# A change to a kernel

A Trainium2 kernel in raw Bass. Each change is traced through the code before it is run; then its result is given, and at the end why.

## The kernel

This version passes the check below.

~~~python
from contextlib import ExitStack
import concourse.bass as bass
from concourse import mybir
F32 = mybir.dt.float32
F32R = mybir.dt.float32r
I32 = mybir.dt.int32
ALU = mybir.AluOpType
ACT = mybir.ActivationFunctionType
AX = mybir.AxisListType
P = 128
BANK = 512
HALVES = 2
PASSES = ((0, 4), (4, 8))
TURN_BANKS = 2
TURN_SLOTS = 3
PIECE_PAIRS = 20
RAW_SLOTS = 3
PRODUCT_SLOTS = 10
FOLDED = 16
SCALAR_PAIRS = 4
X_SLOTS = 3
W_SEMAPHORES = 12
COLD = (9, 3)
GATHER_AHEAD = (0, 4)
VECTOR_SPLITS = 8
class Unit:
    def __init__(self, p, m, tile, tiles, i0, i1):
        self.p, self.m, self.tile, self.tiles, self.i0, self.i1 = p, m, tile, tiles, i0, i1
        self.pairs = tiles * (i1 - i0)
        self.how = "vector"
        self.halvings = 1
class Task:
    def __init__(self, kind, p, n, c0, c1, k0=0, k1=None):
        self.kind, self.p, self.n, self.c0, self.c1 = kind, p, n, c0, c1
        self.k0, self.k1 = k0, k1
class Plan:
    ENGINES = ("sync", "gpsimd", "scalar", "vector", "tensor")
    SIGNAL = 100.0
    def __init__(self, F, D, B, KT, N1, N2):
        self.F, self.D, self.NB = F, D, B // P // HALVES
        assert PASSES[-1][1] == B // P
        per_bank = BANK // D
        self.units, self.pieces, self.tasks = [], [], []
        self.first_half = sum(t1 <= self.NB for _, t1 in PASSES)
        self.stages = [(p, m) for p in range(len(PASSES)) for m in range(1, F)]
        self.of_stage = []
        for p, m in self.stages:
            first = len(self.units)
            if m <= per_bank + 1:
                cuts = [0, m] if m <= per_bank else [0, m // 2, m]
                for t in range(*PASSES[p], TURN_BANKS):
                    self.units += [Unit(p, m, t, TURN_BANKS, a, b) for a, b in zip(cuts, cuts[1:])]
            else:
                parts = -(-m // (TURN_BANKS * per_bank))
                cuts = [m * k // parts for k in range(parts + 1)]
                if cuts[1] in (per_bank, per_bank + 1):
                    cuts[1] = m - per_bank - 2
                for t in range(*PASSES[p]):
                    self.units += [Unit(p, m, t, 1, a, b) for a, b in zip(cuts, cuts[1:])]
            self.of_stage.append(range(first, len(self.units)))
        self.stage_of = [s for s, span in enumerate(self.of_stage) for _ in span]
        for m in range(1, F):
            self.pieces += [(m, a, min(a + PIECE_PAIRS, m)) for a in range(0, m, PIECE_PAIRS)]
        for p in range(HALVES):
            width = B // HALVES
            w = width if p == HALVES - 1 else width // 2
            halves = range(0, width, w)
            cut = 0
            if p == HALVES - 1:
                cut = (F - 2) * (F - 3) // 2 // P
                self.tasks += [Task("zt", p, k, 0, width) for k in range(cut)]
                self.tasks += [Task("h1_part", p, n, 0, width, 0, cut) for n in range(N1)]
            self.tasks += [Task("zt", p, k, 0, width) for k in range(cut, KT)]
            self.tasks += [Task("h1", p, n, c, c + w, cut, KT) for c in halves for n in range(N1)]
            self.tasks += [Task("h2", p, n, c, c + w) for c in halves for n in range(N2)]
            self.tasks += [Task("y", p, 0, c, c + w) for c in halves]
        half, self.place = F - 1, {}
        low, at = half, half
        for m in range(1, F):
            if at + m > low + half or m > half // 2:
                low = half - low
                at = low
            self.place[m] = at
            at += m
        self.low_by, self.out_by = {}, {}
        self.turns, self.folds = [], []
        self.order = {e: [] for e in self.ENGINES}
        self.rehearse()
    def x_on_vector(self, s):
        return s < VECTOR_SPLITS
    def w_at(self, m):
        return self.place[m]
    def overwritten(self, s):
        m = self.stages[s][1]
        mine, found = set(range(self.w_at(m), self.w_at(m) + m)), []
        for k in range(s - 1, -1, -1):
            n = self.stages[k][1]
            theirs = mine & set(range(self.w_at(n), self.w_at(n) + n))
            if theirs:
                found.append(k)
                mine -= theirs
            if not mine:
                break
        return found
    def pieces_of(self, m):
        return [q for q, piece in enumerate(self.pieces) if piece[0] == m]
    def zt_needs(self, task):
        return [u for u, unit in enumerate(self.units)
                if unit.tile // self.NB == task.p and unit.m * (unit.m - 1) // 2 < (task.n + 1) * P]
    def tiles_of(self, p):
        return PASSES[p][1] - PASSES[p][0]
    def reader(self, turn):
        kind, n = turn
        return {"unit": ("product", n), "transpose": ("x_low", n), "mlp": ("mlp_out", n)}[kind]
    def rehearse(self):
        F, D, NB = self.F, self.D, self.NB
        units, pieces, stages, tasks = self.units, self.pieces, self.stages, self.tasks
        done = {}
        now = 0.0
        busy = {e: 0.0 for e in self.ENGINES}
        busy["gpsimd"] = 3500.0
        work = {"scalar": 0.0, "tensor": 0.0, "gpsimd": 0.0}
        todo = {k: 0 for k in ("load", "w_high", "x_high", "transpose", "unit", "product", "x_low",
                               "x_cut", "twin", "store", "fetch", "mlp")}
        todo["fetch"] = F - 1
        gathers = [(p, f, t) for p in range(len(PASSES)) for f in (1, 0, *range(2, F)) for t in range(*PASSES[p])]
        sums = {"scalar": [], "tensor": [], "gpsimd": []}
        finishes, lows, outs = [], [], []
        open_fold = []
        dma_free = [3000.0]
        summing = []
        late_loads = ["w1"]
        def have(*steps):
            return all(done.get(step, 1e12) <= now for step in steps)
        def cols(u):
            return units[u].pairs * D
        def units_done(s, kind="unit"):
            return s < 0 or have((kind, self.of_stage[s][-1]))
        def summed(u):
            return u < 0 or have(("sum", u, 0) if units[u].how == "scalar" else ("finish", u))
        def turn_free():
            return len(self.turns) < TURN_SLOTS or have(self.reader(self.turns[-TURN_SLOTS]))
        def lag(u):
            return todo["product"] - u
        def stage_now():
            return self.stage_of[min(todo["product"], len(units) - 1)]
        def dma(issue, *durations):
            for k, duration in enumerate(durations):
                dma_free[0] = max(dma_free[0], now + (k + 1) * issue + 650) + duration
            return issue * len(durations), dma_free[0] + 930 - now
        def sync():
            s = todo["twin"]
            if s < len(stages) and have(("gather", *stages[s])) and (s < X_SLOTS or have(("transpose", s - X_SLOTS))):
                return ("twin", s), *dma(650, *[182 * self.tiles_of(stages[s][0])] * 2)
            q = todo["load"]
            if q < len(pieces) and (q < RAW_SLOTS or have(("w_low", q - RAW_SLOTS))):
                return ("load", q), *dma(475, max(360, 1.42 * (pieces[q][2] - pieces[q][1]) * D))
            m = todo["store"] + 1
            if m < F and all(have(("w_low", q)) for q in self.pieces_of(m)):
                return ("store", m), *dma(475, 1.42 * m * D)
            s = todo["fetch"]
            if s < len(stages) and units_done(max(self.overwritten(s))) and have(("store", stages[s][1])) \
                    and have(*[("store", k + 1) for k in self.overwritten(s) if k < F - 1]):
                return ("fetch", s), *dma(475, 1.42 * stages[s][1] * D)
            if late_loads and units_done(self.first_half * (F - 1) + 9, "product"):
                return ("w1", 0), 4000, 8000
            return None
        def halving(u):
            return (2.34 - 2.34 / 2 ** units[u].halvings) * cols(u) + 30 * units[u].halvings
        def gpsimd():
            if gathers:
                p, f, _ = gathers[0]
                if p == 0 or stage_now() >= p * (F - 1) + f - GATHER_AHEAD[p]:
                    return ("gather", *gathers[0]), 1040, 2800
            ready = [u for u in sums["gpsimd"] if have(("product", u))]
            if ready and (lag(ready[0]) > T["lag_pool"] or not lows):
                u = ready[0]
                return ("sum", u, 0), halving(u), None
            for q in lows:
                if have(("w_high", q)):
                    return ("w_low", q), 2.36 * (pieces[q][2] - pieces[q][1]) * D + 20, None
            if ready:
                return ("sum", ready[0], 0), halving(ready[0]), None
            if gathers:
                return ("gather", *gathers[0]), 1040, 2800
            return None
        def scalar():
            s = todo["x_high"]
            if s < len(stages) and have(("transpose", s)) and units_done(s - X_SLOTS):
                return ("x_high", s), 0.83 * self.tiles_of(stages[s][0]) * P + 60, None
            s = todo["x_low"]
            if s < len(stages) and not self.x_on_vector(s) and have(("x_cut", s)):
                return ("x_low", s), 0.83 * self.tiles_of(stages[s][0]) * P + 60, None
            q = todo["w_high"]
            if q < len(pieces) and have(("load", q)):
                m = pieces[q][0]
                if all(units_done(k) and have(("store", k + 1)) for k in self.overwritten(m - 1)):
                    return ("w_high", q), 0.83 * (pieces[q][2] - pieces[q][1]) * D + 100, None
            for t in outs:
                if have(("mlp", t)):
                    return ("mlp_out", t), 500, None
            ready = [u for u in sums["scalar"] if have(("product", u))]
            if ready and not summing:
                summing.append(units[ready[0]].pairs)
            if ready:
                n = min(SCALAR_PAIRS, summing[0])
                return ("sum", ready[0], summing[0] - n), 240 * n, None
            return None
        def vector():
            s = todo["x_low"]
            if s < len(stages) and self.x_on_vector(s) and have(("x_high", s)):
                return ("x_low", s), self.tiles_of(stages[s][0]) * P / 0.96 + 70, None
            u = todo["product"]
            s = stage_now()
            for q in lows:
                if have(("w_high", q)) and (pieces[q][0] - 1 <= s or u + T["low_units"] >= self.of_stage[s][-1]
                                            or (pieces[q][0] < T["low_busy"])):
                    return ("w_low", q), (pieces[q][2] - pieces[q][1]) * D / 0.96 + 70, None
            ready = [f for f in finishes if have(("product", f)) and (
                units[f].how == "vector" or have(("sum", f, 1 if units[f].how == "tensor" else 0)))]
            left = {"vector": 1, "tensor": FOLDED / D}
            def finish(f):
                return ("finish", f), cols(f) * left.get(units[f].how, 0.5 ** units[f].halvings) / 0.96 + 70, None
            if ready and (lag(ready[0]) > T["lag_fin"] or units[ready[0]].how == "tensor"):
                return finish(ready[0])
            if u < len(units) and have(("unit", u)) and summed(u - PRODUCT_SLOTS) and \
                    have(*[("gather", units[u].p, f) for f in range(units[u].m)]):
                return ("product", u), cols(u) / 0.96 + 70, None
            if ready:
                return finish(ready[0])
            for t in outs:
                if have(("mlp", t)) and busy["scalar"] > now + 600:
                    return ("mlp_out", t), 600, None
            return None
        def cold(stage):
            return 2 if stage[1] <= COLD[stage[0]] else 1
        def unit_cost(u):
            unit = units[u]
            banks = unit.tiles * -(-(unit.i1 - unit.i0) * D // BANK)
            return max(cols(u) * 0.842, banks * 108) * cold((unit.p, unit.m))
        def tensor():
            s = todo["transpose"]
            if s < len(stages) and have(("twin", s)) and turn_free() and units_done(s - X_SLOTS) \
                    and stage_now() >= s - X_SLOTS:
                return ("transpose", s), 110 * NB * cold(stages[s]), 110 * NB * cold(stages[s]) + 100
            s = todo["x_cut"] = max(todo["x_cut"], VECTOR_SPLITS)
            if s < len(stages) and have(("x_high", s)):
                return ("x_cut", s), 54 * self.tiles_of(stages[s][0]), 54 * self.tiles_of(stages[s][0]) + 200
            u = todo["unit"]
            unit_ok = False
            if u < len(units):
                s = self.stage_of[u]
                p, m = stages[s]
                operands = [("w_low", q) for q in self.pieces_of(m)] if p == 0 else [("fetch", s)]
                unit_ok = turn_free() and have(("x_low", s), *operands)
            folds = open_fold or [f for f in sums["tensor"] if have(("product", f))][:1]
            fold_ok = folds and (open_fold or len(self.folds) < 2 or have(("finish", self.folds[-2])))
            ahead = u - todo["product"]
            if fold_ok and (not unit_ok or ahead >= T["ahead"] or lag(folds[0]) > T["lag_fold"]):
                half = 1 if open_fold else 0
                return ("sum", folds[0], half), cols(folds[0]) * 0.834 + 20, cols(folds[0]) * 0.834 + 200
            if unit_ok and (ahead < T["ahead"] or todo["mlp"] >= len(tasks)):
                return ("unit", u), unit_cost(u), unit_cost(u) + 100
            t = todo["mlp"]
            if t < len(tasks) and turn_free():
                task = tasks[t]
                needs = {"zt": (), "h1_part": ("zt",), "h1": ("zt", "h1_part"), "h2": ("h1",), "y": ("h2",)}
                before = [("mlp_out", k) for k in range(t)
                          if tasks[k].p == task.p and tasks[k].kind in needs[task.kind]]
                if task.kind == "zt":
                    mine = self.zt_needs(task)
                    ok = todo["product"] > max(mine) and all(summed(v) for v in mine) and have(("w1", 0))
                    before += [("mlp_out", k) for k in range(t) if tasks[k].p < task.p]
                else:
                    ok = True
                n = {"zt": 0.85, "h2": 6.8, "y": 3.4}.get(task.kind) or 1.69 * (task.k1 - task.k0 + (task.k0 > 0))
                n *= task.c1 - task.c0
                if ok and have(*before):
                    return ("mlp", t), n, n + 200
            if unit_ok:
                return ("unit", u), unit_cost(u), unit_cost(u) + 100
            return None
        def assign(u):
            unit = units[u]
            if unit.p == 0 and unit.m <= T["vec0"] or unit.p == 1 and unit.m <= T["vec1"]:
                return "vector"
            spare = {"scalar": busy["scalar"] - now + work["scalar"],
                     "tensor": 2.6 * work["tensor"],
                     "gpsimd": max(busy["gpsimd"] - now, 0) + work["gpsimd"]}
            cost = {"scalar": 240 * unit.pairs, "tensor": 1.67 * cols(u), "gpsimd": 1.17 * cols(u)}
            if gathers and (gathers[0][0] == 0):
                spare["gpsimd"] = 1e9
            horizon = SUM_HORIZON[unit.p]
            late = {e: (max(spare[e], 0) + cost[e]) / horizon[e] for e in spare}
            best = min(late, key=late.get)
            if best == "gpsimd" and max(spare[best], 0) + 1.5 * cost[best] < T["deep"]:
                unit.halvings = 2
            return best if late[best] < 1 else "vector"
        pick = {"sync": sync, "gpsimd": gpsimd, "scalar": scalar, "vector": vector, "tensor": tensor}
        events = []
        while True:
            for e in self.ENGINES:
                if busy[e] > now:
                    continue
                found = pick[e]()
                if found is None:
                    continue
                step, cost, latency = found
                busy[e] = now + cost
                ready = now + (latency or cost) + self.SIGNAL
                done[step] = ready
                events += [busy[e], ready]
                self.order[e].append(step)
                kind, n = step[:2]
                if kind in todo:
                    todo[kind] += 1
                if kind in ("unit", "transpose", "mlp"):
                    self.turns.append((kind, n))
                if kind == "w_high":
                    lows.append(n)
                elif kind == "w_low":
                    lows.remove(n)
                    self.low_by[n] = e
                elif kind == "mlp":
                    outs.append(n)
                elif kind == "mlp_out":
                    outs.remove(n)
                    self.out_by[n] = e
                elif kind == "gather":
                    gathers.remove(step[1:])
                    done[step[:3]] = ready
                elif kind == "w1":
                    late_loads.clear()
                elif kind == "product":
                    how = units[n].how = assign(n)
                    if how != "scalar":
                        finishes.append(n)
                    if how != "vector":
                        sums[how].append(n)
                        work[how] += {"scalar": 240 * units[n].pairs, "tensor": 1.67 * cols(n),
                                      "gpsimd": halving(n)}[how]
                elif kind == "finish":
                    finishes.remove(n)
                elif kind == "sum":
                    how = units[n].how
                    work[how] -= cost
                    if how == "tensor" and step[2] == 0:
                        open_fold.append(n)
                        self.folds.append(n)
                    elif how == "scalar" and step[2]:
                        summing[0] = step[2]
                    else:
                        summing.clear() if how == "scalar" else None
                        open_fold.clear() if how == "tensor" else None
                        sums[how].remove(n)
            events = sorted({t for t in events if t > now})
            if not events:
                break
            now = events[0]
        self.end = now
        self.done = done
        assert todo["mlp"] == len(tasks) and not outs, "the rehearsal got stuck"
SUM_HORIZON = ({"scalar": 8000, "tensor": 2000, "gpsimd": 3000},
               {"scalar": 12000, "tensor": 2000, "gpsimd": 6000})
T = dict(deep=2000, lag_pool=6, lag_fold=8, lag_fin=5, low_units=2, low_busy=16, ahead=2, vec0=9, vec1=9)
def build(nc, tables, ids, dense, weights, eye, w1, b1, w2, b2, w3, scratch, out):
    B, F = ids.shape
    D = tables[0].shape[1]
    TILES = B // P
    NB = TILES // HALVES
    WIDTH = NB * P
    PAIRS = F * (F - 1) // 2
    H1, H2 = w2.shape
    K1 = w1.shape[0]
    KT = -(-K1 // P)
    N1, N2 = H1 // P, H2 // P
    assert WIDTH == BANK
    plan = Plan(F, D, B, KT, N1, N2)
    units, pieces, of_stage, stages, tasks = plan.units, plan.pieces, plan.of_stage, plan.stages, plan.tasks
    base = [m * (m - 1) // 2 for m in range(F + 1)]
    with ExitStack() as ctx:
        def sb(name, shape, dt=F32):
            return ctx.enter_context(nc.sbuf_tensor(name, shape, dt))
        def ps(name, shape):
            return ctx.enter_context(nc.psum_tensor(name, shape, F32))
        def sem(name):
            return ctx.enter_context(nc.semaphore(name))
        idx = sb("idx", [P, TILES, F], I32)
        emb = sb("emb", [P, TILES, F * D])
        ident = sb("ident", [P, P])
        minus_ident = sb("minus_ident", [P, P], F32R)
        raw = sb("raw", [P, RAW_SLOTS, PIECE_PAIRS * D])
        wsplit = sb("wsplit", [P, 2 * (F - 1) * D], F32R)
        twin = sb("twin", [P, X_SLOTS, NB, 2, D])
        xsplit = sb("xsplit", [P, X_SLOTS, 2, WIDTH], F32R)
        prod = sb("prod", [P, PRODUCT_SLOTS, TURN_BANKS * BANK])
        z = sb("z", [P, TILES, K1])
        w3_sb = sb("w3_sb", [P, N2])
        b1_sb = sb("b1_sb", [P, N1])
        b2_sb = sb("b2_sb", [P, N2])
        assert N1 * H2 + B <= RAW_SLOTS * PIECE_PAIRS * D
        spare = raw.rearrange("p s c -> p (s c)")
        w2_sb = spare[:, 0:N1 * H2].rearrange("p (k n) -> p k n", k=N1)
        y_sb = spare[0:1, N1 * H2:N1 * H2 + B]
        free = emb[:, 0:NB, :].rearrange("p t c -> p (t c)")
        at = [0, KT * H1, KT * (H1 + WIDTH), KT * (H1 + WIDTH) + N1 * WIDTH,
              KT * (H1 + WIDTH) + (N1 + N2) * WIDTH]
        assert at[-1] <= NB * F * D
        w1_sb = free[:, at[0]:at[1]].rearrange("p (k n) -> p k n", k=KT)
        zt = free[:, at[1]:at[2]].rearrange("p (k b) -> p k b", k=KT)
        h1t = free[:, at[2]:at[3]].rearrange("p (k b) -> p k b", k=N1)
        h2t = free[:, at[3]:at[4]].rearrange("p (k b) -> p k b", k=N2)
        uacc = ps("uacc", [P, TURN_SLOTS, TURN_BANKS, BANK])
        fold = ps("fold", [P, 2, BANK])
        idx_loaded = sem("idx_loaded")
        ident_loaded = sem("ident_loaded")
        mlp_loaded = sem("mlp_loaded")
        gathered = [[sem(f"gathered{p}_{m}") for m in range(F)] for p in range(len(PASSES))]
        raw_loaded = [sem(f"raw_loaded{s}") for s in range(RAW_SLOTS)]
        twin_copied = [sem(f"twin_copied{s}") for s in range(X_SLOTS)]
        w_stored = [sem(f"w_stored{s}") for s in range(W_SEMAPHORES)]
        w_fetched = [sem(f"w_fetched{s}") for s in range(W_SEMAPHORES)]
        w_high_done = sem("w_high_done")
        w_low_by = {"vector": sem("w_low_by_vector"), "gpsimd": sem("w_low_by_gpsimd")}
        x_transposed = sem("x_transposed")
        minus_ready = sem("minus_ready")
        x_high_done = sem("x_high_done")
        x_cut = sem("x_cut")
        x_low_done = sem("x_low_done")
        u_ready = sem("u_ready")
        prod_ready = sem("prod_ready")
        halved = sem("halved")
        folded = sem("folded")
        z_by_vector = sem("z_by_vector")
        z_by_scalar = sem("z_by_scalar")
        mlp_acc = sem("mlp_acc")
        mlp_out_by = {"scalar": sem("mlp_out_by_scalar"), "vector": sem("mlp_out_by_vector")}
        out_stored = sem("out_stored")
        def count(steps):
            return {step[1]: k + 1 for k, step in enumerate(steps)}
        order = plan.order
        finish_count = count([step for step in order["vector"] if step[0] == "finish"])
        sum_count, low_count, out_count = {}, {}, {}
        for e in ("gpsimd", "scalar", "vector", "tensor"):
            sum_count |= count([step for step in order[e] if step[0] == "sum" and step[2] == (e == "tensor")])
            low_count |= count([step for step in order[e] if step[0] == "w_low"])
            out_count |= count([step for step in order[e] if step[0] == "mlp_out"])
        halved_count, halvings = {}, 0
        for step in order["gpsimd"]:
            if step[0] == "sum":
                halvings += units[step[1]].halvings
                halved_count[step[1]] = halvings
        turns = plan.turns
        turn_of = {turn: t for t, turn in enumerate(turns)}
        folds = plan.folds
        def wait_low(eng, q):
            eng.wait_ge(w_low_by[plan.low_by[q]], low_count[q])
        def wait_lows(eng, m):
            for q in plan.pieces_of(m):
                wait_low(eng, q)
        def wait_stored(eng, m):
            eng.wait_ge(w_stored[m % W_SEMAPHORES], 16 * len(range(m, 0, -W_SEMAPHORES)))
        def w_of(m, a, b):
            return slice((plan.w_at(m) + a) * D, (plan.w_at(m) + b) * D)
        def wait_task(eng, t):
            eng.wait_ge(mlp_out_by[plan.out_by[t]], out_count[t])
        def wait_summed(eng, u):
            if units[u].how == "scalar":
                eng.wait_ge(z_by_scalar, sum_count[u])
            else:
                eng.wait_ge(z_by_vector, finish_count[u])
        def wait_z(eng, task):
            mine = plan.zt_needs(task)
            eng.wait_ge(z_by_vector, max(finish_count[u] for u in mine if u in finish_count))
            eng.wait_ge(z_by_scalar, max(sum_count[u] for u in mine if units[u].how == "scalar"))
        def z_of(unit):
            c = base[unit.m] + unit.i0
            return z[:, unit.tile:unit.tile + unit.tiles, c:c + unit.i1 - unit.i0]
        def product_of(u):
            return prod[:, u % PRODUCT_SLOTS, 0:units[u].pairs * D]
        def acc(kind, n):
            return uacc[:, turn_of[kind, n] % TURN_SLOTS, :, :]
        def split_low(eng, q):
            m, a, b = pieces[q]
            eng.wait_ge(w_high_done, q + 1)
            w = wsplit[0:D, w_of(m, a, b)]
            eng.tensor_tensor(w, raw[0:D, q % RAW_SLOTS, 0:(b - a) * D], w.bitcast(F32),
                              ALU.subtract).then_inc(w_low_by[plan.low_by[q]], 1)
        block = ctx.enter_context(nc.Block())
        @block.sync
        def _(sp):
            sp.dma_start(idx[:, :, :], ids.rearrange("(t p) f -> p t f", p=P)).then_inc(idx_loaded, 16)
            sp.dma_start(ident[:, :], eye).then_inc(ident_loaded, 16)
            for kind, n, *_ in order["sync"]:
                if kind == "load":
                    m, a, b = pieces[n]
                    if n >= RAW_SLOTS:
                        wait_low(sp, n - RAW_SLOTS)
                    sp.dma_start(raw[:, n % RAW_SLOTS, 0:(b - a) * D],
                                 weights[:, (base[m] + a) * D:(base[m] + b) * D]
                                 ).then_inc(raw_loaded[n % RAW_SLOTS], 16)
                elif kind == "twin":
                    p, m = stages[n]
                    tiles = slice(*PASSES[p])
                    sp.wait_ge(gathered[p][m], 16 * plan.tiles_of(p))
                    if n >= X_SLOTS:
                        sp.wait_ge(x_transposed, n - X_SLOTS + 1)
                    for k in range(2):
                        sp.dma_start(twin[:, n % X_SLOTS, 0:plan.tiles_of(p), k, :], emb[:, tiles, m * D:(m + 1) * D]
                                     ).then_inc(twin_copied[n % X_SLOTS], 16)
                elif kind == "store":
                    wait_lows(sp, n)
                    sp.dma_start(scratch[:, base[n] * D:base[n + 1] * D], wsplit[:, w_of(n, 0, n)].bitcast(F32)
                                 ).then_inc(w_stored[n % W_SEMAPHORES], 16)
                elif kind == "fetch":
                    p, m = stages[n]
                    if n < 2 * (F - 1):
                        wait_stored(sp, m)
                    for k in plan.overwritten(n):
                        if k < F - 1:
                            wait_stored(sp, k + 1)
                    sp.wait_ge(u_ready, of_stage[plan.overwritten(n)[0]][-1] + 1)
                    sp.dma_start(wsplit[:, w_of(m, 0, m)].bitcast(F32), scratch[:, base[m] * D:base[m + 1] * D]
                                 ).then_inc(w_fetched[n % W_SEMAPHORES], 16)
                elif kind == "w1":
                    wait_lows(sp, F - 1)
                    last = of_stage[plan.first_half * (F - 1) - 1][-1]
                    sp.wait_ge(prod_ready, last + 1)
                    sp.dma_start(z[:, :, PAIRS:K1], dense.rearrange("(t p) f -> p t f", p=P)
                                 ).then_inc(mlp_loaded, 16)
                    sp.dma_start(w2_sb[:, :, :], w2.rearrange("(k p) n -> p k n", p=P)).then_inc(mlp_loaded, 16)
                    sp.dma_start(w3_sb[:, :], w3).then_inc(mlp_loaded, 16)
                    sp.dma_start(b1_sb[:, :], b1).then_inc(mlp_loaded, 16)
                    sp.dma_start(b2_sb[:, :], b2).then_inc(mlp_loaded, 16)
                    full = K1 // P
                    sp.dma_start(w1_sb[:, 0:full, :], w1[0:full * P, :].rearrange("(k p) n -> p k n", p=P)
                                 ).then_inc(mlp_loaded, 16)
                    sp.dma_start(w1_sb[0:K1 - full * P, full, :], w1[full * P:K1, :]).then_inc(mlp_loaded, 16)
            for t, task in enumerate(tasks):
                if task.kind == "y":
                    wait_task(sp, t)
            sp.dma_start(out.rearrange("b o -> o b"), y_sb[:, :]).then_inc(out_stored, 16)
            sp.wait_ge(out_stored, 16)
        @block.gpsimd
        def _(pool):
            pool.wait_ge(idx_loaded, 16)
            for kind, n, *rest in order["gpsimd"]:
                if kind == "gather":
                    m, t = rest
                    pool.indirect_dma_start(
                        emb[:, t, m * D:(m + 1) * D], None, tables[m][:, :],
                        bass.IndirectOffsetOnAxis(ap=idx[:, t, m:m + 1], axis=0)).then_inc(gathered[n][m], 16)
                elif kind == "w_low":
                    split_low(pool, n)
                elif kind == "sum":
                    v = product_of(n).rearrange("p (j d) -> p j d", d=D)
                    pool.wait_ge(prod_ready, n + 1)
                    for k in range(1, units[n].halvings + 1):
                        w = D >> k
                        if k > 1:
                            pool.wait_ge(halved, halved_count[n] - units[n].halvings + k - 1)
                        pool.tensor_tensor(v[:, :, 0:w], v[:, :, 0:w], v[:, :, w:2 * w], ALU.add).then_inc(halved, 1)
        @block.scalar
        def _(act):
            act.wait_ge(ident_loaded, 16)
            act.activation(minus_ident[:, :], ident[:, :], ACT.Copy, scale=-1.0).then_inc(minus_ready, 1)
            for kind, n, *rest in order["scalar"]:
                if kind == "w_high":
                    m, a, b = pieces[n]
                    act.wait_ge(raw_loaded[n % RAW_SLOTS], 16 * (n // RAW_SLOTS + 1))
                    old = plan.overwritten(m - 1)
                    if old:
                        act.wait_ge(u_ready, of_stage[old[0]][-1] + 1)
                    for k in old:
                        wait_stored(act, k + 1)
                    act.activation(wsplit[:, w_of(m, a, b)], raw[:, n % RAW_SLOTS, 0:(b - a) * D],
                                   ACT.Copy).then_inc(w_high_done, 1)
                elif kind == "x_high":
                    act.wait_ge(x_transposed, n + 1)
                    if n >= X_SLOTS:
                        act.wait_ge(u_ready, of_stage[n - X_SLOTS][-1] + 1)
                    rows = plan.tiles_of(stages[n][0]) * P
                    act.activation(xsplit[:, n % X_SLOTS, 0, 0:rows], acc("transpose", n)[:, 0, 0:rows],
                                   ACT.Copy).then_inc(x_high_done, 1)
                elif kind == "x_low":
                    act.wait_ge(x_cut, n + 1 - VECTOR_SPLITS)
                    rows = plan.tiles_of(stages[n][0]) * P
                    act.activation(xsplit[:, n % X_SLOTS, 1, 0:rows], acc("transpose", n)[:, 0, 0:rows],
                                   ACT.Copy).then_inc(x_low_done, 1)
                elif kind == "sum":
                    unit = units[n]
                    act.wait_ge(prod_ready, n + 1)
                    zv, pv, stop, each = z_of(unit), product_of(n), unit.pairs - rest[0], unit.i1 - unit.i0
                    for j in range((stop - 1) // SCALAR_PAIRS * SCALAR_PAIRS, stop):
                        last = act.activation(pv[:, j * D:(j + 1) * D], pv[:, j * D:(j + 1) * D], ACT.Copy,
                                              accum_out=zv[:, j // each, j % each:j % each + 1])
                    if rest[0] == 0:
                        last.then_inc(z_by_scalar, 1)
                elif kind == "mlp_out":
                    task = tasks[n]
                    act.wait_ge(mlp_acc, n + 1)
                    act.wait_ge(mlp_loaded, 7 * 16)
                    cols = slice(task.c0, task.c1)
                    rows = min(P, K1 - task.n * P)
                    src = acc("mlp", n)[:, 0, 0:task.c1 - task.c0]
                    if task.kind == "zt":
                        ins = act.activation(zt[0:rows, task.n, cols], src[0:rows, :], ACT.Copy)
                    elif task.kind == "h1_part":
                        ins = act.activation(h1t[:, task.n, cols], src, ACT.Copy)
                    elif task.kind == "h1":
                        ins = act.activation(h1t[:, task.n, cols], src, ACT.Relu, bias=b1_sb[:, task.n:task.n + 1])
                    elif task.kind == "h2":
                        ins = act.activation(h2t[:, task.n, cols], src, ACT.Relu, bias=b2_sb[:, task.n:task.n + 1])
                    else:
                        y = y_sb[0:1, task.p * WIDTH + task.c0:task.p * WIDTH + task.c1]
                        ins = act.activation(y, src[0:1, :], ACT.Copy)
                    ins.then_inc(mlp_out_by["scalar"], 1)
        @block.vector
        def _(dve):
            seen = [0] * len(PASSES)
            for kind, n, *rest in order["vector"]:
                if kind == "w_low":
                    split_low(dve, n)
                elif kind == "x_low":
                    dve.wait_ge(x_high_done, n + 1)
                    rows = plan.tiles_of(stages[n][0]) * P
                    dve.tensor_tensor(xsplit[:, n % X_SLOTS, 1, 0:rows], acc("transpose", n)[:, 0, 0:rows],
                                      xsplit[:, n % X_SLOTS, 0, 0:rows].bitcast(F32), ALU.subtract).then_inc(x_low_done, 1)
                elif kind == "product":
                    unit = units[n]
                    while seen[unit.p] < unit.m:
                        dve.wait_ge(gathered[unit.p][seen[unit.p]], 16 * plan.tiles_of(unit.p))
                        seen[unit.p] += 1
                    dve.wait_ge(u_ready, n + 1)
                    if n >= PRODUCT_SLOTS:
                        wait_summed(dve, n - PRODUCT_SLOTS)
                    width = (unit.i1 - unit.i0) * D
                    e = emb[:, unit.tile:unit.tile + unit.tiles, unit.i0 * D:unit.i1 * D]
                    if unit.tiles == 1:
                        u_in = acc("unit", n).rearrange("p c n -> p (c n)")[:, 0:width]
                        dve.tensor_tensor(product_of(n), u_in, e[:, 0, :], ALU.mult).then_inc(prod_ready, 1)
                    else:
                        dve.tensor_tensor(product_of(n).rearrange("p (t c) -> p t c", t=unit.tiles),
                                          acc("unit", n)[:, 0:unit.tiles, 0:width], e,
                                          ALU.mult).then_inc(prod_ready, 1)
                elif kind == "finish":
                    unit = units[n]
                    if unit.how == "tensor":
                        dve.wait_ge(folded, sum_count[n])
                        v = fold[:, (sum_count[n] - 1) % 2, 0:unit.pairs * FOLDED].rearrange(
                            "p (t j d) -> p t j d", t=unit.tiles, d=FOLDED)
                    else:
                        v = product_of(n).rearrange("p (t j d) -> p t j d", t=unit.tiles, d=D)
                        if unit.how == "gpsimd":
                            dve.wait_ge(halved, halved_count[n])
                            v = v[:, :, :, 0:D >> unit.halvings]
                        else:
                            dve.wait_ge(prod_ready, n + 1)
                    dve.tensor_reduce(z_of(unit), v, AX.X, ALU.add).then_inc(z_by_vector, 1)
                elif kind == "mlp_out":
                    task = tasks[n]
                    dve.wait_ge(mlp_acc, n + 1)
                    dve.wait_ge(mlp_loaded, 7 * 16)
                    cols = slice(task.c0, task.c1)
                    rows = min(P, K1 - task.n * P)
                    src = acc("mlp", n)[:, 0, 0:task.c1 - task.c0]
                    if task.kind == "zt":
                        ins = dve.tensor_copy(zt[0:rows, task.n, cols], src[0:rows, :])
                    elif task.kind == "h1_part":
                        ins = dve.tensor_copy(h1t[:, task.n, cols], src)
                    elif task.kind == "h1":
                        ins = dve.tensor_scalar(h1t[:, task.n, cols], src, b1_sb[:, task.n:task.n + 1], 0.0,
                                                ALU.add, ALU.max)
                    elif task.kind == "h2":
                        ins = dve.tensor_scalar(h2t[:, task.n, cols], src, b2_sb[:, task.n:task.n + 1], 0.0,
                                                ALU.add, ALU.max)
                    else:
                        y = y_sb[0:1, task.p * WIDTH + task.c0:task.p * WIDTH + task.c1]
                        ins = dve.tensor_copy(y, src[0:1, :])
                    ins.then_inc(mlp_out_by["vector"], 1)
        @block.tensor
        def _(pe):
            pe.wait_ge(ident_loaded, 16)
            def take_turn(kind, n):
                t = turn_of[kind, n] - TURN_SLOTS
                if t >= 0:
                    kind, n = turns[t]
                    if kind == "unit":
                        pe.wait_ge(prod_ready, n + 1)
                    elif kind == "transpose":
                        pe.wait_ge(x_low_done, n + 1)
                    else:
                        wait_task(pe, n)
            def wait_operand(p, kind, col, t):
                for k, task in enumerate(tasks[:t]):
                    if task.p == p and task.kind == kind and task.c0 <= col < task.c1:
                        wait_task(pe, k)
            for kind, n, *rest in order["tensor"]:
                if kind == "transpose":
                    pe.wait_ge(twin_copied[n % X_SLOTS], 32 * (n // X_SLOTS + 1))
                    take_turn(kind, n)
                    tiles = plan.tiles_of(stages[n][0])
                    for t in range(tiles):
                        last = pe.matmul(acc(kind, n)[:, 0, t * P:(t + 1) * P],
                                         twin[:, n % X_SLOTS, t, :, :].rearrange("p k d -> p (k d)"), ident[:, :],
                                         start=(t == 0), stop=(t == tiles - 1), is_transpose=True)
                    last.then_inc(x_transposed, 1)
                elif kind == "x_cut":
                    pe.wait_ge(minus_ready, 1)
                    pe.wait_ge(x_high_done, n + 1)
                    rows = plan.tiles_of(stages[n][0]) * P
                    pe.matmul(acc("transpose", n)[:, 0, 0:rows], minus_ident[:, :], xsplit[:, n % X_SLOTS, 0, 0:rows],
                              start=False, stop=True, skip_group_check=True).then_inc(x_cut, 1)
                elif kind == "unit":
                    unit = units[n]
                    s = unit.p * (F - 1) + unit.m - 1
                    if n == of_stage[s][0]:
                        pe.wait_ge(x_low_done, s + 1)
                        if unit.p == 0:
                            wait_lows(pe, unit.m)
                        else:
                            before = len(range(s % W_SEMAPHORES, F - 1, W_SEMAPHORES))
                            pe.wait_ge(w_fetched[s % W_SEMAPHORES], 16 * (s // W_SEMAPHORES + 1 - before))
                    take_turn(kind, n)
                    width = (unit.i1 - unit.i0) * D
                    w0 = w_of(unit.m, unit.i0, unit.i1).start
                    for t in range(unit.tiles):
                        b0 = (unit.tile + t - PASSES[unit.p][0]) * P
                        for part in range(2):
                            for c in range(0, width, BANK):
                                w = min(BANK, width - c)
                                last = pe.matmul(acc(kind, n)[:, t + c // BANK, 0:w],
                                                 xsplit[:, s % X_SLOTS, part, b0:b0 + P],
                                                 wsplit[:, w0 + c:w0 + c + w],
                                                 start=(part == 0), stop=(part == 1))
                    last.then_inc(u_ready, 1)
                elif kind == "sum":
                    half = rest[0]
                    k = folds.index(n)
                    if half == 0:
                        pe.wait_ge(prod_ready, n + 1)
                        if k >= 2:
                            pe.wait_ge(z_by_vector, finish_count[folds[k - 2]])
                    v = product_of(n).rearrange("p (j d) -> p j d", d=D)
                    dst = fold[:, k % 2, 0:units[n].pairs * FOLDED].rearrange("p (j d) -> p j d", d=FOLDED)
                    parts = D // FOLDED
                    for o in range(half * parts // 2, (half + 1) * parts // 2):
                        last = pe.matmul(dst, ident[:, :], v[:, :, o * FOLDED:(o + 1) * FOLDED],
                                         start=(o == 0), stop=(o == parts - 1))
                    if half == 1:
                        last.then_inc(folded, 1)
                elif kind == "mlp":
                    task = tasks[n]
                    if task.kind == "zt":
                        wait_z(pe, task)
                        pe.wait_ge(mlp_loaded, 7 * 16)
                    if task.kind == "zt" and task.n == 0 and task.p:
                        for k in range(n - 2, n):
                            wait_task(pe, k)
                    take_turn(kind, n)
                    dst = acc(kind, n)[:, 0, 0:task.c1 - task.c0]
                    cols = slice(task.c0, task.c1)
                    if task.kind == "zt":
                        rows = min(P, K1 - task.n * P)
                        for t in range(NB):
                            last = pe.transpose(dst[0:rows, t * P:(t + 1) * P],
                                                z[:, task.p * NB + t, task.n * P:task.n * P + rows], ident[:, :])
                    elif task.kind in ("h1", "h1_part"):
                        if task.k0:
                            wait_operand(task.p, "h1_part", task.c0, n)
                            pe.matmul(dst, ident[:, :], h1t[:, task.n, cols], start=True, stop=False)
                        wait_operand(task.p, "zt", task.c0, n)
                        for k in range(task.k0, task.k1):
                            rows = min(P, K1 - k * P)
                            last = pe.matmul(dst, w1_sb[0:rows, k, task.n * P:(task.n + 1) * P], zt[0:rows, k, cols],
                                             start=(k == 0), stop=(k == task.k1 - 1))
                    elif task.kind == "h2":
                        wait_operand(task.p, "h1", task.c0, n)
                        for k in range(N1):
                            last = pe.matmul(dst, w2_sb[:, k, task.n * P:(task.n + 1) * P], h1t[:, k, cols],
                                             start=(k == 0), stop=(k == N1 - 1))
                    else:
                        wait_operand(task.p, "h2", task.c0, n)
                        for k in range(N2):
                            last = pe.matmul(dst[0:1, :], w3_sb[:, k:k + 1], h2t[:, k, cols],
                                             start=(k == 0), stop=(k == N2 - 1))
                    last.then_inc(mlp_acc, 1)
def kernel(**inputs):
    import numpy as np
    import concourse.bacc as bacc
    from concourse import mybir as mb
    from concourse.bass_utils import run_bass_kernel_spmd as run
    B, F = inputs["ids"].shape
    i_of, j_of = np.triu_indices(F, k=1)
    order = np.lexsort((i_of, j_of))
    W = np.asarray(inputs["L0_rec_W"])
    D = W.shape[1]
    w1 = np.asarray(inputs["W_top1"])
    pairs = len(order)
    arrays = {f"tbl_{f}": np.asarray(inputs[f"tbl_{f}"]) for f in range(F)}
    arrays |= {
        "ids": np.asarray(inputs["ids"]),
        "dense": np.asarray(inputs["dense_ctx"]),
        "weights": np.concatenate([W[order].transpose(2, 0, 1).reshape(D, pairs * D)] * 2, axis=0),
        "eye": np.eye(P, dtype=np.float32),
        "w1": np.concatenate([w1[order], w1[pairs:]], axis=0),
        "b1": np.asarray(inputs["b_top1"]).reshape(-1, P).T,
        "w2": np.asarray(inputs["W_top2"]),
        "b2": np.asarray(inputs["b_top2"]).reshape(-1, P).T,
        "w3": np.asarray(inputs["W_top3"]).reshape(-1, P).T,
    }
    nc = bacc.Bacc("TRN2", target_bir_lowering=False, num_devices=1)
    arrays = {f"in_{k}": np.ascontiguousarray(a) for k, a in arrays.items()}
    ap = {k: nc.dram_tensor(k, a.shape, mb.dt.from_np(a.dtype), kind="ExternalInput").ap()
          for k, a in arrays.items()}
    out = nc.dram_tensor("out_y", (B, 1), mb.dt.from_np(np.dtype("float32")), kind="ExternalOutput").ap()
    scratch = nc.dram_tensor("split_weights", (P, pairs * D), mb.dt.float32, kind="Internal").ap()
    build(nc, [ap[f"in_tbl_{f}"] for f in range(F)], ap["in_ids"], ap["in_dense"], ap["in_weights"], ap["in_eye"],
          ap["in_w1"], ap["in_b1"], ap["in_w2"], ap["in_b2"], ap["in_w3"], scratch, out)
    result = run(nc, [arrays], core_ids=[0])
    return result.results[0]["out_y"]
~~~

## The check

Each version is built for the chip and then run in the instruction-level simulator with its race detector on. The run must end, and the outputs must be finite and agree with the reference within bounds. A version can fail by a data race, a semaphore race, a deadlock, NaN or inf, wrong values, a read of memory that it has not written, or a refusal by the build. The simulator fills memory that was never written with NaN and refuses most reads of bytes that still belong to an earlier tile. The race detector takes semaphore waits and drains, with what follows from them, as order. Queue order serves between TensorE's matmuls and transposes, except in the row-tile case below; on another engine it does not order a compute instruction's write after an earlier compute instruction's read, whatever the distance. It also counts as data races, when nothing orders them, two engines on one PSUM bank and 32-partition quadrant, reads included; two matmuls from different row tiles of one tiling mode into one bank and quadrant; and two Pool instructions in which different Q7 cores both read or both write the same 16 partitions, the cores being counted from each operand's start partition. A wait on an engine's compute instruction covers its earlier compute instructions. Most reads of SBUF or PSUM bytes last written under another tensor's name are refused, padding included.

## Change 1, to the kernel above

~~~diff
--- before.py
+++ after.py
@@ -21,7 +21,7 @@
 X_SLOTS = 3
 W_SEMAPHORES = 12
 COLD = (9, 3)
-GATHER_AHEAD = (0, 4)
+GATHER_AHEAD = (0, 2)
 VECTOR_SPLITS = 8
 class Unit:
     def __init__(self, p, m, tile, tiles, i0, i1):
@@ -63,17 +63,20 @@
             self.pieces += [(m, a, min(a + PIECE_PAIRS, m)) for a in range(0, m, PIECE_PAIRS)]
         for p in range(HALVES):
             width = B // HALVES
-            w = width if p == HALVES - 1 else width // 2
-            halves = range(0, width, w)
-            cut = 0
-            if p == HALVES - 1:
+            w, cut = width // 2, 0
+            if p < HALVES - 1:
+                self.tasks += [Task("zt", p, k, 0, width) for k in range(KT)]
+            else:
                 cut = (F - 2) * (F - 3) // 2 // P
+                self.late_tasks = len(self.tasks) + cut + N1
                 self.tasks += [Task("zt", p, k, 0, width) for k in range(cut)]
                 self.tasks += [Task("h1_part", p, n, 0, width, 0, cut) for n in range(N1)]
-            self.tasks += [Task("zt", p, k, 0, width) for k in range(cut, KT)]
-            self.tasks += [Task("h1", p, n, c, c + w, cut, KT) for c in halves for n in range(N1)]
-            self.tasks += [Task("h2", p, n, c, c + w) for c in halves for n in range(N2)]
-            self.tasks += [Task("y", p, 0, c, c + w) for c in halves]
+            for c in range(0, width, w):
+                if cut:
+                    self.tasks += [Task("zt", p, k, c, c + w) for k in range(cut, KT)]
+                self.tasks += [Task("h1", p, n, c, c + w, cut, KT) for n in range(N1)]
+                self.tasks += [Task("h2", p, n, c, c + w) for n in range(N2)]
+                self.tasks += [Task("y", p, 0, c, c + w)]
         half, self.place = F - 1, {}
         low, at = half, half
         for m in range(1, F):
@@ -105,8 +108,9 @@
     def pieces_of(self, m):
         return [q for q, piece in enumerate(self.pieces) if piece[0] == m]
     def zt_needs(self, task):
+        first = task.p * self.NB
         return [u for u, unit in enumerate(self.units)
-                if unit.tile // self.NB == task.p and unit.m * (unit.m - 1) // 2 < (task.n + 1) * P]
+                if task.c0 // P <= unit.tile - first < -(-task.c1 // P) and unit.m * (unit.m - 1) // 2 < (task.n + 1) * P]
     def tiles_of(self, p):
         return PASSES[p][1] - PASSES[p][0]
     def reader(self, turn):
@@ -259,14 +263,29 @@
             if fold_ok and (not unit_ok or ahead >= T["ahead"] or lag(folds[0]) > T["lag_fold"]):
                 half = 1 if open_fold else 0
                 return ("sum", folds[0], half), cols(folds[0]) * 0.834 + 20, cols(folds[0]) * 0.834 + 200
+            found = mlp(0)
+            if found:
+                return found
             if unit_ok and (ahead < T["ahead"] or todo["mlp"] >= len(tasks)):
                 return ("unit", u), unit_cost(u), unit_cost(u) + 100
+            found = mlp(1)
+            if found:
+                return found
+            if unit_ok:
+                return ("unit", u), unit_cost(u), unit_cost(u) + 100
+            return None
+        def mlp(urgent):
             t = todo["mlp"]
             if t < len(tasks) and turn_free():
                 task = tasks[t]
+                due = min((stage_now() - 2 * self.F - T["pace0"]) * T["pace"], self.late_tasks)
+                if not urgent and (t >= due and not (t > self.late_tasks and T["late"]) or
+                                   todo["unit"] - todo["product"] < T["mlp_ahead"]):
+                    return None
                 needs = {"zt": (), "h1_part": ("zt",), "h1": ("zt", "h1_part"), "h2": ("h1",), "y": ("h2",)}
                 before = [("mlp_out", k) for k in range(t)
-                          if tasks[k].p == task.p and tasks[k].kind in needs[task.kind]]
+                          if tasks[k].p == task.p and tasks[k].kind in needs[task.kind]
+                          and tasks[k].c0 <= task.c0 < tasks[k].c1]
                 if task.kind == "zt":
                     mine = self.zt_needs(task)
                     ok = todo["product"] > max(mine) and all(summed(v) for v in mine) and have(("w1", 0))
@@ -277,8 +296,6 @@
                 n *= task.c1 - task.c0
                 if ok and have(*before):
                     return ("mlp", t), n, n + 200
-            if unit_ok:
-                return ("unit", u), unit_cost(u), unit_cost(u) + 100
             return None
         def assign(u):
             unit = units[u]
@@ -361,8 +378,8 @@
         self.done = done
         assert todo["mlp"] == len(tasks) and not outs, "the rehearsal got stuck"
 SUM_HORIZON = ({"scalar": 8000, "tensor": 2000, "gpsimd": 3000},
-               {"scalar": 12000, "tensor": 2000, "gpsimd": 6000})
-T = dict(deep=2000, lag_pool=6, lag_fold=8, lag_fin=5, low_units=2, low_busy=16, ahead=2, vec0=9, vec1=9)
+               {"scalar": 14000, "tensor": 2000, "gpsimd": 6000})
+T = dict(deep=2000, lag_pool=2, lag_fold=8, lag_fin=8, low_units=1, low_busy=20, ahead=2, pace0=-30, pace=0.8, late=0, mlp_ahead=0, vec0=4, vec1=9)
 def build(nc, tables, ids, dense, weights, eye, w1, b1, w2, b2, w3, scratch, out):
     B, F = ids.shape
     D = tables[0].shape[1]
@@ -755,15 +772,16 @@
                         wait_z(pe, task)
                         pe.wait_ge(mlp_loaded, 7 * 16)
                     if task.kind == "zt" and task.n == 0 and task.p:
-                        for k in range(n - 2, n):
-                            wait_task(pe, k)
+                        for k in range(n):
+                            if tasks[k].kind == "y":
+                                wait_task(pe, k)
                     take_turn(kind, n)
                     dst = acc(kind, n)[:, 0, 0:task.c1 - task.c0]
                     cols = slice(task.c0, task.c1)
                     if task.kind == "zt":
                         rows = min(P, K1 - task.n * P)
-                        for t in range(NB):
-                            last = pe.transpose(dst[0:rows, t * P:(t + 1) * P],
+                        for t in range(task.c0 // P, task.c1 // P):
+                            last = pe.transpose(dst[0:rows, t * P - task.c0:(t + 1) * P - task.c0],
                                                 z[:, task.p * NB + t, task.n * P:task.n * P + rows], ident[:, :])
                     elif task.kind in ("h1", "h1_part"):
                         if task.k0:
~~~

### Trace

1. The hunks in order.
 - `GATHER_AHEAD` (0,4) to (0,2): start of pass-1 gathers on Pool.
 - Task list: MLP half 1 now uses `w = width // 2`; late `zt`, `h1`, `h2`, `y` run column half by column half; half 0 keeps full-width `zt`, with `y` after each column half; adds `late_tasks`.
 - `zt_needs`: selects units by the tile range of the task's columns.
 - Rehearsal `tensor()`: new `mlp(0)` and `mlp(1)`, pacing, column filter in `before`.
 - Constants: scalar horizon 14000, several `T` values, `vec0` 9 to 4.
 - Emission: PE waits for every earlier `y` before half 1's first `zt`; `zt` transposes only tiles `c0//P` to `c1//P`.

2. Sizes. `WIDTH == BANK` gives NB = 4 and B = 1024. The twin transpose puts `2*D` on 128 output partitions, so D = 64 and `per_bank` = 8. F is not printed; F = 27 serves as an example: cut = 25*24//2//128 = 2, PAIRS = 351, and KT = 3 if K1 = 364. Half 0 is zt 0..2 (0..512), then h1, h2, y for 0..256, then for 256..512. Half 1 is zt 0, 1 and h1_part full width, then zt 2, h1, h2, y for each column half.

3. Gathers. Could a later gate strand the rehearsal? Stage F-1+m-1 needs gather m. The gate opens at `stage_now >= F-1+m-2`, one stage earlier: m=1 opens at stage F-2, the last pass-0 stage. Pool also gathers when idle. Twin DMAs and products wait on `gathered[p][m]` at 16*4. Destinations are emb tiles 4..7, away from the `free` alias on tiles 0..3. No cycle appears.

4. `zt_needs`. For half 1, c=0, first = 4: `0 <= unit.tile - 4 < 2` takes tiles 4 and 5. Two-tile units start at tiles 4 and 6, so a unit at 4 covers both tiles and none straddles the cut. For c=256, `2 <= ... < 4` takes 6 and 7. For half 0, offsets 0..3 match the old test. `wait_z` takes the maximum finish count and maximum scalar count; both semaphores increment in engine order, so the maximum covers every contributor. An empty scalar maximum would fail construction, but n=0 reaches m up to 16, and with horizons of 8000 and 14000 scalar should receive some of the one-tile units. The exact assignment needs the rehearsal and is a small residual.

5. Transpose indices. For c0=256: t=2,3; destination `t*P - 256` gives 0..128 and 128..256, within the 256-wide `dst`; source tile `4+t` gives 6 and 7. The output copy writes `zt[0:rows, n, 256:512]` from `src` of width 256. For c0=0, t=0,1 likewise; for full width, t=0..3. Every zt byte that h1 or h1_part reads is written once per half.

6. Operand waits. h1 at c=256 calls `wait_operand(1, "zt", 256, n)`: full zt 0 and 1 match 0<=256<512, and late zt 2 with c0=256 matches. The c=0 zt 2 does not match, correctly, as its columns are not read. h1_part matches too. h2 and y of a column half select h1 and h2 of that half. h1 reads `h1t[:, n, cols]` on PE, and its copy overwrites those columns only after `mlp_acc`, which covers the read. The rehearsal's filter is the same `c0` containment test.

7. Reuse between halves. The old wait on tasks n-2 and n-1 depended on both `y` tasks being last. Does the new loop cover all reads of half 0's zt, h1t and h2t? Half 1's zt n=0 occurs once when cut>0, and PE waits there on both half-0 y outputs. Each y waited on its h2 outputs, those on h1, those on zt. Half-1 copies wait `mlp_acc` for later PE work, so old PE reads and writes by either copy engine are ordered before them. The rehearsal requires all half-0 `mlp_out` steps there too, so PE cannot wait on something ordered later.

8. `mlp(0)` and deadlock. With F=27, `due` is (stage_now-24)*0.8, capped at `late_tasks`; zt additionally requires `("w1",0)`, i.e. products through stage 35. Moving MLP earlier uses `uacc` turns among units: a turn t waits for the reader of t-3 through `take_turn`, and `turn_free` required the same in rehearsal. Emitted waits match completed rehearsal steps, so each queue follows one topological order. `mlp` is a closure resolved at call time and does not use `unit_ok`. `mlp(1)` skips pacing, so the tail drains and final `y` waits are reachable.

9. The early MLP data. w1, w2, biases and dense land after `wait_lows(F-1)` and `prod_ready` for all pass-0 products. Those products imply the twin copies and transposes of tiles 0..3 and all raw consumption. PE and both copy engines wait `mlp_loaded` at 112, the full seven DMAs, so earlier scheduling cannot read aliased emb or raw data.

10. `vec0=4` newly lets two-tile units m=5..9 in pass 0 leave Vector. Take m=9, second unit: i0=4, i1=9, each=5, pairs=10, 640 product columns. Scalar's j=5 writes `zv[:,1,0:1]`, right for the (t j) layout. Tensor folds 10*16=160 columns, under 512; two fold banks are guarded by `finish_count[folds[k-2]]`. Pool would halve the same contiguous layout, all operands starting at partition 0, so each core keeps its own 16 partitions; its second step waits `halved`. `finish` rearranges (t j d) with t=2. All legal.

11. Slot reuse under `lag_fin=8`. A finish can be deferred to lag 9, while product u needs u-10 summed. When u = f+9 the finish takes priority; if its helper is unfinished, product f+10 stays blocked. `wait_summed` names the same completion, so Vector's own finish precedes its wait.

12. Does rescheduling disturb shared `x_low_done`, incremented by Vector for stages 0..7 and Scalar from 8? Scalar's first needs x_cut 8 on PE. With transpose 7 followed by two turns, transpose 8's `take_turn` waits `x_low_done >= 8`. If a stage-5 unit precedes transpose 7, that particular turn does not cover it, and the order rests on a later turn or a stage-7 unit placed before x_cut 8. The placement depends on the altered rehearsal and cannot be settled exactly here; this is the remaining semaphore-race risk.

13. Weighing. No certain fault follows. The riskiest access is half 1's rewriting of zt/h1t while half 0's tasks are reordered; it is closed by `if tasks[k].kind == "y": wait_task(pe, k)`. Split columns, sources and waits agree. The schedule-dependent x_low handover remains possible but unproven, so the forecast is a pass.

Verdict before the run: it passes the check (chance of passing: 82 in 100).

### Result

The version deadlocked.

~~~text
DeadlockException: Deadlock detected!
simulate(): machine quiescent with 7 timeline(s) still parked — deadlock:
  Core 0: PE waits for SP, SP waits for PL, PL waits for DVE, DVE waits for PE.
  Core 0: PE is stuck at I-10865 (EventSemaphore, just before kernel.py:721): twin_copied2 (Sem188) is 608 and must be >= 640. SP I-580 (DMACopy, kernel.py:526) would add 16, but comes 1 instruction after I-579, where SP is stuck; 13 more instructions would add to it.
  Core 0: SP is stuck at I-579 (EventSemaphore, just before kernel.py:526): gathered1_21 (Sem164) is 48 and must be >= 64. PL I-1798 (DMACopy, kernel.py:567) would add 16, but comes 3 instructions after I-1793, where PL is stuck.
  Core 0: PL is stuck at I-1793 (TensorTensor, kernel.py:579): prod_ready (Sem222) is 325 and must be >= 326. DVE I-7209 (TensorTensor, kernel.py:658) would add 1, but comes 1 instruction after I-7208, where DVE is stuck; 194 more instructions would add to it.
  Core 0: DVE is stuck at I-7208 (EventSemaphore, just before kernel.py:658): u_ready (Sem221) is 325 and must be >= 326. PE I-10882 (Matmult, kernel.py:749) would add 1, but comes 14 instructions after I-10865, where PE is stuck; 194 more instructions would add to it.
  Core 0: ACT is stuck at I-4402 (EventSemaphore, just before kernel.py:600): x_transposed (Sem216) is 59 and must be >= 60. PE I-10869 (Matmult, kernel.py:721) would add 1, but comes 4 instructions after I-10865, where PE is stuck; 18 more instructions would add to it.
~~~

## Trying a fix

PE's transpose needs `twin_copied2` at 640 = 32 * 20, so it is stage 59; SP's twin 59 needs `gathered1_21` at 64 (39 + 21 - 1 gives F = 40). Pool has issued three of four gathers and sits at line 579 in the sum of unit 325, whose product needs unit 325, queued on PE behind transpose 59. The rehearsal allowed this: `done[step[:3]] = ready` marks a feature gathered after any one tile, so twin 59 was placed once the third gather was ready, with a sum between it and the fourth. `GATHER_AHEAD` 2 set it off: priority now starts at stage 58 instead of 56, so idle-time gathers get interrupted during stage 57. The repair must mark a feature only at its last tile, which serves twins and products alike; restoring 4 would only hide the slip.

~~~diff
--- before.py
+++ after.py
@@ -346,5 +346,6 @@
                 elif kind == "gather":
                     gathers.remove(step[1:])
-                    done[step[:3]] = ready
+                    if step[3] == PASSES[n][1] - 1:
+                        done[step[:3]] = ready
                 elif kind == "w1":
                     late_loads.clear()
~~~

Gathers leave the list in tile order, so the last tile's step follows the other three on Pool. Twin and product steps are then placed only after all four gathers, matching the emitted waits for 64, and the cycle cannot be planned. Pool still gathers when idle, so the rehearsal should not get stuck. Later pass-1 steps and helper choices may move, and the rest of the kernel has not yet run; a hidden race there, or in the `x_low_done` handover, is the remaining risk. Chance of passing: 87 in 100.

The patched version passed the check.

The run confirms that the plan completes and the waits now agree; the patched version was not run on a chip. The patch cures the fault: readiness now stands for all four tiles, and no emitted wait was added or relaxed. It keeps all of change 1, giving up only the early placement of twins and products that a partly gathered feature allowed. "once the third gather was ready" is not settled: an earlier tile's entry, ready before the next overwrote it, could also have placed the twin.

## Why change 1 failed

The rule that decides the case comes from the kernel's own planner. The queues follow the order in which the rehearsal places steps. If each step is placed only after every increment that its emitted waits count, the queues cannot close a cycle; a step placed sooner can close one. For the twin, the planner's check on the gathers was one entry in `done`, which a single tile could set. With `GATHER_AHEAD` 4, forcing began at the stage where the gate `stage_now() >= s - X_SLOTS` opens for the transpose, which likely protected these lines before the change.

A chip would hang too: the Trainium skill's page "Debugging Trainium Hangs" names an unsatisfiable set of semaphore waits as a cause.

The trace in hindsight. Step 3 went wrong. It asked whether a later gate could strand the rehearsal, noted that "Pool also gathers when idle" and that twins wait for 16*4, and closed with "No cycle appears". It compared the gate with stage F-1+m-1, not with the transpose, which may be placed `X_SLOTS` stages earlier.

Step 8 then assumed "Emitted waits match completed rehearsal steps", which does not hold for gathers, so its conclusion that "each queue follows one topological order" falls too. Step 13's "No certain fault follows" and its forecast of a pass rested on both. Reading the planner's `elif kind == "gather":` branch beside `sp.wait_ge(gathered[p][m], 16 * plan.tiles_of(p))`, and then `gpsimd()`, where a ready sum can precede the idle gather, shows how a sum may fall between tiles.

The example F = 27 is not the run's; the message gives 40. Step 12's `x_low_done` worry was left open. The repair changes none of its emission lines, and the patched version passed with no race reported.

To carry over. When a change retimes a planner that orders queues, check that each readiness key the planner records, together with its other conditions, covers everything the emitted wait counts, here all four tiles and not one. Compare the new lead with the earliest place at which PE can stand behind it, here a transpose up to `X_SLOTS` stages ahead.
